# A change to a kernel

A Trainium2 kernel in raw Bass. Each change is traced through the code before it is run; then its result is given, and at the end why.

## The inputs

From the reference program:

~~~python
kernel_name = 'mk_lm_tower_d2_tok_ids1024_r4_046d5b'
~~~

The reference program's inputs, by name, type and shape:

~~~text
x: int32 [4, 512]
L0_tok_tok_emb: float32 [50257, 256]
L0_tok_pos_emb: float32 [5000, 256]
L0_tok_W_in: float32 [4, 1024, 256]
L0_tok_conv_w: float32 [4, 512, 1, 4]
L0_tok_conv_b: float32 [4, 512]
L0_tok_W_B: float32 [4, 64, 512]
L0_tok_W_C: float32 [4, 512, 64]
L0_tok_D_vec: float32 [4, 512]
L0_tok_W_out: float32 [4, 256, 512]
L0_tok_ln_g: float32 [4, 256]
L0_tok_ln_b: float32 [4, 256]
L0_attn_in_proj_w: float32 [256, 1024]
L0_attn_conv_w: float32 [512, 1, 4]
L0_attn_conv_b: float32 [512]
L0_attn_x_proj_w: float32 [512, 33]
L0_attn_dt_w: float32 [512]
L0_attn_dt_b: float32 [512]
L0_attn_A_log: float32 [512, 16]
L0_attn_D: float32 [512]
L0_attn_out_proj_w: float32 [512, 256]
L0_ffn_slot_query: float32 [1, 16, 256]
L0_ffn_d_Wq: float32 [256, 256]
L0_ffn_d_Wk: float32 [256, 256]
L0_ffn_d_Wv: float32 [256, 256]
L0_ffn_d_Wo: float32 [256, 256]
L0_ffn_d_bq: float32 [256]
L0_ffn_d_bk: float32 [256]
L0_ffn_d_bv: float32 [256]
L0_ffn_d_bo: float32 [256]
L0_ffn_c_Wq: float32 [256, 256]
L0_ffn_c_Wk: float32 [256, 256]
L0_ffn_c_Wv: float32 [256, 256]
L0_ffn_c_Wo: float32 [256, 256]
L0_ffn_c_bq: float32 [256]
L0_ffn_c_bk: float32 [256]
L0_ffn_c_bv: float32 [256]
L0_ffn_c_bo: float32 [256]
L0_ffn_e_ln_g: float32 [16, 256]
L0_ffn_e_ln_b: float32 [16, 256]
L0_ffn_e_W1: float32 [16, 256, 1024]
L0_ffn_e_b1: float32 [16, 1024]
L0_ffn_e_Wg: float32 [16, 256, 1024]
L0_ffn_e_bg: float32 [16, 1024]
L0_ffn_e_W2: float32 [16, 1024, 256]
L0_ffn_e_b2: float32 [16, 256]
L1_attn_in_proj_w: float32 [1024, 256]
L1_attn_conv_w: float32 [512, 64, 4]
L1_attn_conv_b: float32 [512]
L1_attn_ln_g: float32 [512]
L1_attn_ln_b: float32 [512]
L1_attn_fc_w: float32 [256, 512]
L1_attn_fc_b: float32 [256]
L1_attn_cproj_w: float32 [512, 256]
L1_attn_cproj_b: float32 [512]
L1_attn_out_w: float32 [256, 512]
L1_ffn_Wg: float32 [8, 256]
L1_ffn_W1: float32 [8, 704, 256]
L1_ffn_W2: float32 [8, 256, 704]
L1_ffn_W3: float32 [8, 704, 256]
~~~

## The kernel

This version passes the check below. Parts that the changes do not touch are left out, as marked.

~~~python
from contextlib import ExitStack
import numpy as np
import concourse.bass as bass
from concourse import mybir
ALU = mybir.AluOpType
ACT = mybir.ActivationFunctionType
F32 = mybir.dt.float32
I32 = mybir.dt.int32
U32 = mybir.dt.uint32
AX = mybir.AxisListType
P = 128
D = 256
KD = D // P
B = 4
T = 512
TT = T // P
INNER = 512
MI = INNER // P
EPS = 1e-5
START = 8
def at(eng, sem, done):
    eng.wait_ge(sem, done + START)
def embed_stage(nc, K, a):
    with ExitStack() as ctx:
# ... lines 25 to 28 left out
        embedded = sem("embedded")
        block = ctx.enter_context(nc.Block())
        h, ident = K["h"], K["ident"]
        @block.sync
        def _(sp):
            sp.dma_start(idx[:, :], a["x"]).then_inc(ids_loaded, 16)
            sp.dma_start(pos[:, :, :], a["pos_emb"][0:T, :].rearrange("(t p) d -> p t d", p=P)).then_inc(pos_loaded, 16)
        @block.gpsimd
        def _(pool):
            pool.memset(ident[:, :], 0.0).then_inc(filled, 1)
            pool.memset(K["ones"][:, :], 1.0).then_inc(filled, 1)
            pool.memset(K["mhalf"][:, :], -0.5).then_inc(filled, 1)
            pool.memset(K["eps"][:, :], EPS).then_inc(filled, 1)
            pool.wait_ge(filled, 1)
            pool.affine_select(out=ident[:, :], in_=ident[:, :], compare_op=ALU.not_equal, fill=1.0,
                               base=0, pattern=[[-1, P]], channel_multiplier=1).then_inc(filled, 1)
            pool.wait_ge(ids_loaded, 16)
            for n in range(B * TT):
                pool.indirect_dma_start(
                    out=h[:, n // TT, n % TT, :], out_offset=None, in_=a["tok_emb"][:, :],
                    in_offset=bass.IndirectOffsetOnAxis(ap=idx[:, n:n + 1].bitcast(U32), axis=0),
# ... lines 50 to 55 stand in the diff
                    dve.wait_ge(rows_gathered, 16 * B * TT)
                dve.tensor_tensor(h[:, b, :, :], h[:, b, :, :], pos[:, :, :], ALU.add).then_inc(embedded, 1)
def token_stage(nc, K, a):
    L, N, DECAY, INP, TAPS = 4, 64, 0.95, 0.05, 4
    with ExitStack() as ctx:
        sem = lambda n: K["sem"](n)
        sb = lambda n, s, d=F32: ctx.enter_context(nc.sbuf_tensor(n, s, d))
        h, ident, bank = K["h"], K["ident"], K["bank"]
        w_in = sb("w_in", [P, KD, 2 * INNER])
# ... lines 65 to 71 left out
        xT = sb("xT", [P, 2, KD, T])
# ... lines 73 to 75 left out
        hs = sb("hs", [N, 2, T])
        yt = sb("yt", [P, 2, T])
        yg = sb("yg", [P, 2, MI, T])
# ... lines 79 to 88 left out
        xT_psum, xT_ready = sem("xT_psum"), sem("xT_ready")
        p_psum, p_tap, p_conv1, p_conv2, p_conv, u_ready = sem("p_psum"), sem("p_tap"), sem("p_conv1"), sem("p_conv2"), sem("p_conv"), sem("u_ready")
        g_psum, g_ready = sem("g_psum"), sem("g_ready")
        bu_psum, hs_ready = sem("bu_psum"), sem("hs_ready")
        y_psum, yt_ready, yg_ready = sem("y_psum"), sem("yt_ready"), sem("yg_ready")
# ... lines 94 to 269 left out
                        pool.tensor_tensor(ve[:, b % 2, :], mv[:, b % 2, :, 1], K["eps"][:, 0:TT], ALU.add).then_inc(veps, 1)
                        at(pool, veps, l * B + b + 1)
                        at(pool, xn_ready, l * B + max(0, b - 1))
                        pool.tensor_tensor(rstd[:, b % 2, :], ve[:, b % 2, :], K["mhalf"][:, 0:TT], ALU.pow).then_inc(rstd_ready, 1)
# ... lines 274 to 288 left out
class Norm:
    def __init__(self, ctx, nc, K, name, banks):
        sem = lambda n: K["sem"](f"{name}_{n}")
        sb = lambda n, s: ctx.enter_context(nc.sbuf_tensor(f"{name}_{n}", s, F32))
        self.h, self.ident, self.K = K["h"], K["ident"], K
# ... lines 294 to 296 left out
        self.xn, self.xT = sb("xn", [P, TT, D]), sb("xT", [P, KD, T])
        self.stats, self.var, self.veps, self.rstd_ready = sem("stats"), sem("var"), sem("veps"), sem("rstd_ready")
        self.xn_ready, self.xT_psum, self.xT_ready = sem("xn_ready"), sem("xT_psum"), sem("xT_ready")
        self.sems = (self.stats, self.var, self.veps, self.rstd_ready, self.xn_ready, self.xT_psum, self.xT_ready)
    def dve_stats(self, dve, b, hb=None):
        hb = b if hb is None else hb
        for t in range(TT):
            i = dve.bn_stats(self.st[:, t, :], self.h[:, hb, t, :])
        i.then_inc(self.stats, 1)
        at(dve, self.stats, b + 1)
        at(dve, self.veps, b)
        dve.memset(self.spare[:, :], 0.0)
        for t in range(TT):
            i = dve.bn_aggr(self.mv[:, t, :], self.st[:, t, :])
        i.then_inc(self.var, 1)
    def pool_rstd(self, pool, b):
        at(pool, self.var, b + 1)
        at(pool, self.rstd_ready, b)
        pool.tensor_tensor(self.ve[:, :], self.mv[:, :, 1], self.K["eps"][:, 0:TT], ALU.add).then_inc(self.veps, 1)
        at(pool, self.veps, b + 1)
        at(pool, self.xn_ready, b)
        pool.tensor_tensor(self.rstd[:, :], self.ve[:, :], self.K["mhalf"][:, 0:TT], ALU.pow).then_inc(self.rstd_ready, 1)
    def dve_apply(self, dve, b, hb=None):
        hb = b if hb is None else hb
        at(dve, self.rstd_ready, b + 1)
        at(dve, self.xT_psum, b)
        for t in range(TT):
            i = dve.tensor_scalar(self.xn[:, t, :], self.h[:, hb, t, :], self.mv[:, t, 0:1], self.rstd[:, t:t + 1],
                                  ALU.subtract, ALU.mult)
        i.then_inc(self.xn_ready, 1)
    def pe_turn(self, pe, b):
        at(pe, self.xn_ready, b + 1)
        for k in range(KD):
            for t in range(TT):
                mm = pe.transpose(self.banks[k][:, t * P:(t + 1) * P], self.xn[:, t, k * P:(k + 1) * P], self.ident[:, :])
        mm.then_inc(self.xT_psum, 1)
    def act_copy(self, act, b):
        at(act, self.xT_psum, b + 1)
        for k in range(KD):
            i = act.activation(self.xT[:, k, :], self.banks[k][:, :], ACT.Copy)
        i.then_inc(self.xT_ready, 1)
# ... lines 338 to 340 left out
def scan_stage(nc, K, a):
    S, SP2, LIM, SURE = 16, 8, 10000.0, 9000.0
    with ExitStack() as ctx:
# ... lines 344 to 350 stand in the diff
        acc, xc, sz = sb("acc", [P, 2, T]), sb("xc", [P, MI, T]), sb("sz", [P, MI, T])
        pre, soft = sb("pre", [P, MI, T]), sb("soft", [P, MI, T])
        dt, bc = sb("dt", [P, MI, T]), sb("bc", [P, TT, 2 * S])
        dtxT, w = sb("dtxT", [P, TT, INNER]), sb("w", [P, 2, TT, INNER])
# ... lines 355 to 361 stand in the diff
        loaded, neg_a_ready, w_dt_ready = sem("loaded"), sem("neg_a_ready"), sem("w_dt_ready")
        p_psum, p_tap, p_conv1, p_conv2, p_conv, xc_ready = sem("p_psum"), sem("p_tap"), sem("p_conv1"), sem("p_conv2"), sem("p_conv"), sem("xc_ready")
        z_psum, sz_ready = sem("z_psum"), sem("sz_ready")
        bc_psum, bc_ready, raw_psum = sem("bc_psum"), sem("bc_ready"), sem("raw_psum")
        pre_ready, abs_ready, exp_ready, ln_ready, dt_ready, dtx_ready = (
            sem("pre_ready"), sem("abs_ready"), sem("exp_ready"), sem("ln_ready"), sem("dt_ready"), sem("dtx_ready"))
        dtxT_psum, dtxT_ready = sem("dtxT_psum"), sem("dtxT_ready")
        w_pool, w_act, dA_ready, dBx_psum, hs_ready, hsT_psum, y_zero, y_added = (
            sem("w_pool"), sem("w_act"), sem("dA_ready"), sem("dBx_psum"), sem("hs_ready"), sem("hsT_psum"), sem("y_zero"), sem("y_added"))
        yT_psum, y2_ready, yg_ready, o_psum, h_ready = sem("yT_psum"), sem("y2_ready"), sem("yg_ready"), sem("o_psum"), sem("h_ready")
        block = ctx.enter_context(nc.Block())
        @block.sync
        def _(sp):
            start(sp, *nm.sems, absmax_psum, bnd, absmax_ready, allmax_ready, clips_ready, p_psum, p_tap, p_conv1, p_conv2, p_conv, xc_ready, z_psum, sz_ready, bc_psum, bc_ready, raw_psum,
                  pre_ready, abs_ready, exp_ready, ln_ready, dt_ready, dtx_ready, dtxT_psum, dtxT_ready, w_pool, w_act, dA_ready,
                  dBx_psum, hs_ready, hsT_psum, y_zero, y_added, yT_psum, y2_ready, yg_ready, o_psum, h_ready)
            for to, src in ((w_in[:, :, :], a["s2_in"]), (w_x[:, :, :], a["s2_x"]), (w_out[:, :, :], a["s2_out"]),
                            (par[:, :], a["s2_par"]), (a_log[:, :, :], a["s2_alog"])):
                sp.dma_start(to, src).then_inc(loaded, 16)
        @block.tensor
# ... lines 382 to 391 stand in the diff
                        mm = pe.matmul(bank[2 + m % 2][:, :], w_in[:, k, m * P:(m + 1) * P], nm.xT[:, k, :], start=(k == 0), stop=(k == KD - 1))
                    mm.then_inc(p_psum, 1)
                    at(pe, sz_ready, b * MI + m)
                    for k in range(KD):
                        mm = pe.matmul(bank[4][:, :], w_in[:, k, INNER + m * P:INNER + (m + 1) * P], nm.xT[:, k, :], start=(k == 0), stop=(k == KD - 1))
                    mm.then_inc(z_psum, 1)
                at(pe, xc_ready, (b + 1) * MI)
                for k in range(MI):
                    mm = pe.matmul(bank[6][:, :], w_dt[:, k, :], xc[:, k, :], start=(k == 0), stop=(k == MI - 1))
                mm.then_inc(raw_psum, 1)
                for t in range(TT):
# ... lines 403 to 436 stand in the diff
                        mm = pe.transpose(bank[c][:, t * P:(t + 1) * P], y[:, t, c * P:(c + 1) * P], ident[:, :])
                    mm.then_inc(yT_psum, 1)
                at(pe, yg_ready, (b + 1) * MI)
                for g in range(2):
                    for t in range(2):
                        for k in range(MI):
                            mm = pe.matmul(bank[4 + g][:, t * D:(t + 1) * D], yg[:, k, (2 * g + t) * P:(2 * g + t + 1) * P], w_out[:, k, :],
# ... lines 444 to 446 left out
        def _(act):
            act.wait_ge(loaded, 80)
# ... lines 449 to 456 stand in the diff
                for m in range(MI):
# ... lines 458 to 462 left out
                    act.activation(sz[:, m, :], bank[4][:, :], ACT.Silu).then_inc(sz_ready, 1)
# ... lines 464 to 466 left out
                for m in range(MI):
                    at(act, pre_ready, b * MI + m + 1)
# ... lines 469 to 471 left out
                    act.activation(soft[:, m, :], soft[:, m, :], ACT.Exp, scale=-1.0).then_inc(exp_ready, 1)
# ... lines 473 to 478 stand in the diff
                with act.Fori(0, SP2) as j:
                    at(act, bc_ready, b + 1)
                    at(act, dt_ready, (b + 1) * MI)
                    at(act, dtxT_ready, (b + 1) * TT)
                    for p in range(2):
                        at(act, hs_ready, b * (S * MI) + j * (2 * MI) + (p - 1) * MI)
                        for c in range(MI):
                            act.activation(dA[:, p, c, :], dt[:, c, :], ACT.Exp, scale=neg_a[:, c, :][:, bass.ds(j * 2 + p, 1)]).then_inc(dA_ready, 1)
                        at(act, dBx_psum, b * (S * MI) + j * (2 * MI) + (p - 1) * MI)
                        for t in (2, 3):
                            act.activation(w[:, p, t, :], dtxT[:, t, :], ACT.Copy, scale=bc[:, t, :][:, bass.ds(j * 2 + p, 1)]).then_inc(w_act, 1)
        @block.vector
        def _(dve):
            dve.wait_ge(loaded, 80)
            dve.tensor_scalar(a_log[:, :, :], a_log[:, :, :], -6.0, 6.0, ALU.max, ALU.min).then_inc(neg_a_ready, 1)
            for k in range(MI):
                dve.tensor_scalar(w_dt[:, k, :], K["ones"][:, :], w_x[:, k, 0:1], None, ALU.mult).then_inc(w_dt_ready, 1)
            dve.wait_ge(neg_a_ready, 2)
            dve.tensor_reduce(a_inv[:, :], neg_a[:, :, :], AX.X, ALU.min).then_inc(w_dt_ready, 1)
            dve.wait_ge(w_dt_ready, MI + 1)
# ... lines 499 to 507 stand in the diff
                        at(dve, got, b * MI + m + 1)
                        dve.scalar_tensor_tensor(acc[:, m % 2, i:T], pb[:, 0:T - i], par[:, 4 * m + 3 - i:4 * m + 4 - i],
                                                 acc[:, m % 2, i:T], ALU.mult, ALU.add).then_inc(done, 1)
                at(dve, yg_ready, b * MI)
                for m in range(MI):
                    at(dve, raw_psum, b + 1)
# ... lines 514 to 533 stand in the diff
                dve.tensor_tensor(bound[:, :], allmax[0:1, 0:1], allmax[0:1, 1:2], ALU.mult).then_inc(clips_ready, 1)
                at(dve, clips_ready, b * 2 + 1)
                dve.tensor_scalar(clips[:, :], bound[:, :], SURE, None, ALU.is_le).then_inc(clips_ready, 1)
# ... lines 537 to 572 stand in the diff
                    dve.tensor_tensor(hb, bank[4 + g][:, :], hb, ALU.add).then_inc(h_ready, 1)
# ... lines 574 to 581 stand in the diff
                    for p in range(2):
# ... lines 583 to 589 stand in the diff
def slot_stage(nc, K, a):
    H, NS, F = 16, 16, 1024
    HS, R, KF = H * NS, B * NS, F // P
    G, GW = 4, 32
    NQ = NS // G
    with ExitStack() as ctx:
        sem = lambda n: K["sem"]("s3_" + n)
        sb = lambda n, s, d=F32: ctx.enter_context(nc.sbuf_tensor("s3_" + n, s, d))
        h, ident, bank = K["h"], K["ident"], K["bank"]
        nm = Norm(ctx, nc, K, "s3n", (bank[0], bank[1]))
# ... lines 600 to 607 left out
        qh, qblk, md, sbias = sb("qh", [P, KD, NS]), sb("qblk", [P, KD, HS]), sb("md", [P, KD, HS]), sb("sbias", [P, 2])
        mx, top, nb, sm, rs = (sb(n, [P, 2]) for n in ("mx", "top", "nb", "sm", "rs"))
        pr, prT, gT = sb("pr", [P, 2, T]), sb("prT", [P, TT, HS]), sb("gT", [P, KD, HS])
        own, att, attb = sb("own", [P, KD, HS]), sb("att", [P, B, KD, NS]), sb("attb", [P, KD, R])
        o, qbo, st, mv, ve, rstd, on, og, ob = (sb("o", [R, D]), sb("qbo", [R, D]), sb("st", [R, 6]), sb("mv", [R, 2]), sb("ve", [R, 1]),
                                               sb("rstd", [R, 1]), sb("on", [R, D]), sb("og", [R, D]), sb("ob", [R, D]))
        oT, hT, oTb, o2T = (sb(n, [P, KD, NS, B]) for n in ("oT", "hT", "oTb", "o2T"))
# ... lines 615 to 623 stand in the diff
        bias_zero, hx_ready, ugT_psum, ugT_ready, yx_ready, yT_psum = sem("bias_zero"), sem("hx_ready"), sem("ugT_psum"), sem("ugT_ready"), sem("yx_ready"), sem("yT_psum")
        mask1, masked, setup_pe, setup_dve, qblk_ready = sem("mask1"), sem("masked"), sem("setup_pe"), sem("setup_dve"), sem("qblk_ready")
# ... lines 626 to 630 left out
        u_psum, pre_ready, silu_ready, ug_ready, y_psum, o2_ready = (sem(n) for n in ("u_psum", "pre_ready", "silu_ready", "ug_ready", "y_psum", "o2_ready"))
# ... lines 632 to 643 left out
        def _(sp):
# ... lines 645 to 655 left out
            with sp.Fori(0, NQ) as q:
                at(sp, pre_ready, q * 4)
                for g in range(G):
                    sp.dma_start(e_bias[GW * g:GW * g + B, :], a["s3_bias"][bass.ds(q * G + g, 1), :].broadcast_to([B, 2 * F])).then_inc(bias_loaded, 16)
# ... lines 660 to 843 left out
                dve.tensor_scalar(bqw[:, k, :], K["ones"][:, :], cols[:, k, 3:4], None, ALU.mult)
# ... lines 845 to 947 left out
        def _(pool):
# ... lines 949 to 951 left out
            pool.tensor_tensor(ve[:, :], mv[:, 1:2], K["eps"][0:R, 0:1], ALU.add).then_inc(jpool, 1)
            pool.wait_ge(jpool, 1)
            pool.tensor_tensor(rstd[:, :], ve[:, :], K["mhalf"][0:R, 0:1], ALU.pow).then_inc(jpool, 1)
# ... lines 955 to 962 left out
def conv_stage(nc, K, a):
    TAPS, H1 = 4, T + 3
    with ExitStack() as ctx:
        sem = lambda n: K["sem"]("s4_" + n)
        sb = lambda n, s, d=F32: ctx.enter_context(nc.sbuf_tensor("s4_" + n, s, d))
        h, ident, bank = K["h"], K["ident"], K["bank"]
        nm = Norm(ctx, nc, K, "s4n", (bank[0], bank[1]))
        w_in, w_cv, w_fc, w_cp, w_out = (sb("w_in", [P, KD, 2 * INNER]), sb("w_cv", [P, MI, TAPS, P]), sb("w_fc", [P, MI, D]),
                                         sb("w_cp", [P, KD, INNER]), sb("w_out", [P, MI, D]))
        par = sb("par", [P, 4 * MI + KD])
        hc, sg, r = sb("hc", [P, MI, H1]), sb("sg", [P, MI, T]), sb("r", [P, MI, T])
# ... lines 974 to 976 left out
        p_psum, hc_ready, g_psum, sg_ready, cv_psum, r_ready = (sem(n) for n in ("p_psum", "hc_ready", "g_psum", "sg_ready", "cv_psum", "r_ready"))
        rT_psum, stats, var, veps, rstd_ready, rn_ready = (sem(n) for n in ("rT_psum", "stats", "var", "veps", "rstd_ready", "rn_ready"))
        rnT_psum, rnT_ready, f_psum, f_ready, cp_psum, r2_ready, o_psum, h_ready = (
            sem(n) for n in ("rnT_psum", "rnT_ready", "f_psum", "f_ready", "cp_psum", "r2_ready", "o_psum", "h_ready"))
        block = ctx.enter_context(nc.Block())
        @block.sync
        def _(sp):
            start(sp, *nm.sems, p_psum, hc_ready, g_psum, sg_ready, cv_psum, r_ready, rT_psum, stats, var, veps, rstd_ready, rn_ready,
# ... lines 985 to 992 left out
        @block.tensor
# ... lines 994 to 1029 stand in the diff
                    mm.then_inc(rnT_psum, 1)
                at(pe, rnT_ready, b * MI + MI)
# ... lines 1032 to 1041 left out
                at(pe, r2_ready, b * MI + MI)
# ... lines 1043 to 1046 left out
                    mm.then_inc(o_psum, 1)
# ... lines 1048 to 1062 stand in the diff
                    act.activation(rnT[:, c, :], bank[4 + c][:, :], ACT.Identity, bias=par[:, 8 + c:9 + c], scale=par[:, 4 + c:5 + c]).then_inc(rnT_ready, 1)
                for m in range(KD):
                    at(act, f_psum, b * KD + m + 1)
                    at(act, cp_psum, b * MI)
                    act.activation(f[:, m, :], bank[m][:, :], ACT.Silu, bias=par[:, 16 + m:17 + m]).then_inc(f_ready, 1)
        @block.vector
        def _(dve):
# ... lines 1070 to 1079 stand in the diff
                for t in range(TT):
# ... lines 1081 to 1094 left out
                for m in range(MI):
                    at(dve, cp_psum, b * MI + m + 1)
                    dve.scalar_tensor_tensor(r2[:, m, :], bank[2 + m % 2][:, :], par[:, 12 + m:13 + m], r[:, m, :], ALU.add, ALU.add).then_inc(r2_ready, 1)
                for g in range(2):
                    at(dve, o_psum, b * 2 + g + 1)
                    hb = h[:, b, 2 * g:2 * g + 2, :].rearrange("p t d -> p (t d)")
# ... lines 1101 to 1108 stand in the diff
                at(pool, veps, b + 1)
                at(pool, rn_ready, b * TT)
                pool.tensor_tensor(rstd[:, :], ve[:, :], K["mhalf"][:, 0:TT], ALU.pow).then_inc(rstd_ready, 1)
def expert_stage(nc, K, a, out):
    E, F, TOK = 8, 704, B * T
    NTT = TOK // P
    NT = (2 * TOK + E * (P - 1)) // P
    U = 3
# ... lines 1117 to 1119 left out
    with ExitStack() as ctx:
        sem = lambda n: K["sem"]("s5_" + n)
        sb = lambda n, s, d=F32: ctx.enter_context(nc.sbuf_tensor("s5_" + n, s, d))
        h, ident, bank = K["h"], K["ident"], K["bank"]
        X = nc.dram_tensor("expert_inputs", (NT * P, D), F32, kind="Internal").ap()
# ... lines 1125 to 1255 left out
        xt, xT = sb("xt", [P, U, D]), sb("xT", [P, U, KD, P])
# ... lines 1257 to 1379 left out
        G = 4
        yg = sb("yg", [P, G, 2, D])
        gathered, added, out_written = [sem(f"gathered{g}") for g in range(G)], sem("added"), sem("out_written")
        with nc.Block() as block:
            @block.gpsimd
            def _(pool):
                for t in range(NTT):
                    if t >= G:
                        pool.wait_ge(added, 2 * (t - G + 1))
                    for k in range(2):
                        pool.indirect_dma_start(out=yg[:, t % G, k, :], out_offset=None, in_=Y[:, :],
                                                in_offset=bass.IndirectOffsetOnAxis(ap=slots[:, k, t:t + 1].bitcast(U32), axis=0)).then_inc(gathered[t % G], 16)
            @block.vector
            def _(dve):
                for t in range(NTT):
                    dve.wait_ge(gathered[t % G], 32 * (t // G + 1))
                    for k in range(2):
                        ht = h[:, t // TT, t % TT, :]
                        dve.scalar_tensor_tensor(ht, yg[:, t % G, k, :], wts[:, k, t:t + 1], ht, ALU.mult, ALU.add).then_inc(added, 1)
                        dve.wait_ge(added, 2 * t + k + 1)
            @block.sync
            def _(sp):
                for b in range(B):
                    sp.wait_ge(added, 2 * TT * (b + 1))
                    sp.dma_start(out[b].rearrange("(t p) d -> p t d", p=P), h[:, b, :, :]).then_inc(out_written, 16)
                sp.wait_ge(out_written, 16 * B)
def write_out(nc, K, out):
# ... lines 1407 to 1418 stand in the diff
            made.append(nc.alloc_semaphore(name))
            return made[-1]
        K["sem"] = new_semaphore
        for stage in (embed_stage, token_stage, scan_stage, slot_stage, conv_stage):
            stage(nc, K, a)
            nc.clear_and_free_semaphores(made)
            nc.all_engine_barrier()
            made.clear()
        expert_stage(nc, K, a, out)
def kernel(**inputs):
    import concourse.bacc as _bacc
    from concourse.bass_utils import run_bass_kernel_spmd as _run
    i = {k: np.asarray(v) for k, v in inputs.items()}
    L = 4
# ... lines 1433 to 1492 left out
~~~

## The check

Each version is built for the chip and then run in the instruction-level simulator with its race detector on. The run must end, and the outputs must be finite and agree with the reference within bounds. A version can fail by a data race, a semaphore race, a deadlock, NaN or inf, wrong values, a read of memory that it has not written, or a refusal by the build. The simulator fills memory that was never written with NaN and refuses most reads of bytes that still belong to an earlier tile. The race detector takes semaphore waits and drains, with what follows from them, as order. Queue order serves between TensorE's matmuls and transposes, except in the row-tile case below; on another engine it does not order a compute instruction's write after an earlier compute instruction's read, whatever the distance. It also counts as data races, when nothing orders them, two engines on one PSUM bank and 32-partition quadrant, reads included; two matmuls from different row tiles of one tiling mode into one bank and quadrant; and two Pool instructions in which different Q7 cores both read or both write the same 16 partitions, the cores being counted from each operand's start partition. A wait on an engine's compute instruction covers its earlier compute instructions. Most reads of SBUF or PSUM bytes last written under another tensor's name are refused, padding included.

## Change 1, to the kernel above

~~~diff
--- before.py
+++ after.py
@@ -50,6 +50,7 @@
                 ).then_inc(rows_gathered, 16)
         @block.vector
         def _(dve):
+            dve.memset(h[:, B, :, :], 0.0).then_inc(embedded, 1)
             dve.wait_ge(pos_loaded, 16)
             for b in range(B):
                 if b == 0:
@@ -344,7 +345,7 @@
         sem = lambda n: K["sem"]("s2_" + n)
         sb = lambda n, s, d=F32: ctx.enter_context(nc.sbuf_tensor("s2_" + n, s, d))
         h, ident, bank = K["h"], K["ident"], K["bank"]
-        nm = Norm(ctx, nc, K, "s2n", (bank[0], bank[1]))
+        nm = Norm(ctx, nc, K, "s2n", (bank[4], bank[6]))
         w_in, w_x, w_dt, w_out = sb("w_in", [P, KD, 2 * INNER]), sb("w_x", [P, MI, 33]), sb("w_dt", [P, MI, P]), sb("w_out", [P, MI, D])
         par = sb("par", [P, 16 + 4 * MI])
         a_log, neg_a = sb("a_log", [P, MI, S]), sb("neg_a", [P, MI, S])
@@ -355,7 +356,7 @@
         dA, hs, y = sb("dA", [P, 2, MI, T]), sb("hs", [P, 2, MI, T]), sb("y", [P, TT, INNER])
         dtx, y2 = soft, pre
         yg = sb("yg", [P, MI, T])
-        a_inv, absmax, allmax, bound, clips = sb("a_inv", [P, MI]), sb("absmax", [P, 2]), sb("allmax", [1, 2]), sb("bound", [1, 1]), sb("clips", [1, 1], I32)
+        a_inv, xmax, dtmax, reach, absmax, allmax, bound, clips = sb("a_inv", [P, MI]), sb("xmax", [P, MI]), sb("dtmax", [P, MI]), sb("reach", [P, MI]), sb("absmax", [P, 2]), sb("allmax", [1, 2]), sb("bound", [1, 1]), sb("clips", [1, 1], I32)
         step_sum = sb("step_sum", [P, 1])
         absmax_psum = sem("absmax_psum")
         bnd, absmax_ready, allmax_ready, clips_ready = sem("bnd"), sem("absmax_ready"), sem("allmax_ready"), sem("clips_ready")
@@ -382,10 +383,10 @@
         def _(pe):
             pe.wait_ge(loaded, 80)
             pe.wait_ge(w_dt_ready, MI)
+            nm.pe_turn(pe, 0)
             with pe.Fori(0, B) as b:
+                at(pe, nm.xT_ready, b + 1)
                 at(pe, h_ready, b * 2)
-                nm.pe_turn(pe, b)
-                at(pe, nm.xT_ready, b + 1)
                 for m in range(MI):
                     at(pe, p_conv, b * MI + max(0, m - 1))
                     for k in range(KD):
@@ -403,34 +404,45 @@
                     for k in range(MI):
                         mm = pe.matmul(bank[5][:, t * 2 * S:(t + 1) * 2 * S], xc[:, k, t * P:(t + 1) * P], w_x[:, k, 1:33], start=(k == 0), stop=(k == MI - 1))
                 mm.then_inc(bc_psum, 1)
-                at(pe, absmax_ready, (b + 1) * 2)
-                for i in range(2):
-                    mm = pe.transpose(bank[7][0:1, i * P:(i + 1) * P], absmax[:, i:i + 1], ident[:, :])
-                mm.then_inc(absmax_psum, 1)
+                at(pe, pre_ready, (b + 1) * MI)
+                at(pe, sz_ready, (b + 1) * MI)
+                nm.pe_turn(pe, b + 1)
                 at(pe, dtx_ready, (b + 1) * MI)
                 for t in range(TT):
                     for k in range(MI):
                         mm = pe.transpose(bank[t][:, k * P:(k + 1) * P], dtx[:, k, t * P:(t + 1) * P], ident[:, :])
                     mm.then_inc(dtxT_psum, 1)
-                with pe.Fori(0, SP2) as j:
-                    at(pe, dtxT_ready, (b + 1) * TT)
-                    at(pe, bc_ready, b + 1)
-                    at(pe, pre_ready, (b + 1) * MI)
-                    for p in range(2):
-                        at(pe, w_pool, b * (2 * S) + j * 4 + 2 * p + 2)
-                        at(pe, w_act, b * (2 * S) + j * 4 + 2 * p + 2)
+                at(pe, absmax_ready, (b + 1) * 2)
+                for i in range(2):
+                    mm = pe.transpose(bank[7][0:1, i * P:(i + 1) * P], absmax[:, i:i + 1], ident[:, :])
+                mm.then_inc(absmax_psum, 1)
+                def turn_input(p, s):
+                    at(pe, w_pool, b * (2 * S) + s * 2 + 2)
+                    at(pe, w_act, b * (2 * S) + s * 2 + 2)
+                    for c in range(MI):
+                        at(pe, hs_ready, b * (S * MI) + (s - 1) * MI + c + 1)
+                        for t in range(TT):
+                            mm = pe.transpose(bank[c][:, t * P:(t + 1) * P], w[:, p, t, c * P:(c + 1) * P], ident[:, :])
+                        mm.then_inc(dBx_psum, 1)
+                def turn_state(p, s):
+                    at(pe, hs_ready, b * (S * MI) + (s + 1) * MI)
+                    for t in range(TT):
+                        at(pe, y_added, b * (S * TT) + (s - 1) * TT + t + 1)
                         for c in range(MI):
-                            at(pe, hs_ready, b * (S * MI) + j * (2 * MI) + (p - 1) * MI + c + 1)
-                            for t in range(TT):
-                                mm = pe.transpose(bank[c][:, t * P:(t + 1) * P], w[:, p, t, c * P:(c + 1) * P], ident[:, :])
-                            mm.then_inc(dBx_psum, 1)
-                    for p in range(2):
-                        at(pe, hs_ready, b * (S * MI) + j * (2 * MI) + (p + 1) * MI)
-                        for t in range(TT):
-                            at(pe, y_added, b * (S * TT) + j * (2 * TT) + (p - 1) * TT + t + 1)
-                            for c in range(MI):
-                                mm = pe.transpose(bank[4 + t][:, c * P:(c + 1) * P], hs[:, p, c, t * P:(t + 1) * P], ident[:, :])
-                            mm.then_inc(hsT_psum, 1)
+                            mm = pe.transpose(bank[4 + t][:, c * P:(c + 1) * P], hs[:, p, c, t * P:(t + 1) * P], ident[:, :])
+                        mm.then_inc(hsT_psum, 1)
+                at(pe, dtxT_ready, (b + 1) * TT)
+                at(pe, bc_ready, b + 1)
+                at(pe, nm.xT_ready, b + 2)
+                turn_input(0, 0)
+                with pe.Fori(0, SP2 - 1) as j:
+                    turn_input(1, 2 * j + 1)
+                    turn_state(0, 2 * j)
+                    turn_input(0, 2 * j + 2)
+                    turn_state(1, 2 * j + 1)
+                turn_input(1, S - 1)
+                turn_state(0, S - 2)
+                turn_state(1, S - 1)
                 at(pe, y_added, (b + 1) * (S * TT))
                 for c in range(MI):
                     for t in range(TT):
@@ -449,8 +461,8 @@
             act.wait_ge(neg_a_ready, 1)
             act.activation(neg_a[:, :, :], a_log[:, :, :], ACT.Exp).then_inc(neg_a_ready, 1)
             act.wait_ge(neg_a_ready, 3)
+            nm.act_copy(act, 0)
             with act.Fori(0, B) as b:
-                nm.act_copy(act, b)
                 def silu_x(m):
                     at(act, p_conv, b * MI + m + 1)
                     act.activation(xc[:, m, :], acc[:, m % 2, :], ACT.Silu).then_inc(xc_ready, 1)
@@ -473,6 +485,7 @@
                 for m in range(MI):
                     at(act, exp_ready, b * MI + m + 1)
                     act.activation(soft[:, m, :], soft[:, m, :], ACT.Ln, bias=1.0).then_inc(ln_ready, 1)
+                nm.act_copy(act, b + 1)
                 for t in range(TT):
                     at(act, dtxT_psum, b * TT + t + 1)
                     act.activation(dtxT[:, t, :], bank[t][:, :], ACT.Copy).then_inc(dtxT_ready, 1)
@@ -499,9 +512,12 @@
             dve.reciprocal(a_inv[:, :], a_inv[:, :]).then_inc(w_dt_ready, 1)
             dve.wait_ge(w_dt_ready, MI + 2)
             dve.tensor_scalar(neg_a[:, :, :], neg_a[:, :, :], -1.0, None, ALU.mult).then_inc(neg_a_ready, 1)
+            nm.dve_stats(dve, 0)
+            nm.dve_apply(dve, 0)
+            dve.memset(y[:, :, :], 0.0).then_inc(y_zero, 1)
             with dve.Fori(0, B) as b:
-                nm.dve_stats(dve, b)
-                nm.dve_apply(dve, b)
+                nm.dve_stats(dve, b + 1)
+                nm.dve_apply(dve, b + 1)
                 for m in range(MI):
                     pb = bank[2 + m % 2]
                     for i, got, done in ((1, p_tap, p_conv1), (2, p_conv1, p_conv2), (3, p_conv2, p_conv)):
@@ -514,20 +530,22 @@
                     dve.tensor_scalar(pre[:, m, :], bank[6][:, :], par[:, 20 + m:21 + m], par[:, 24 + m:25 + m], ALU.mult, ALU.add).then_inc(pre_ready, 1)
                 at(dve, bc_psum, b + 1)
                 dve.tensor_copy(bc[:, :, :].rearrange("p t s -> p (t s)"), bank[5][:, 0:TT * 2 * S]).then_inc(bc_ready, 1)
+                dve.tensor_reduce(xmax[:, :], xc[:, :, :], AX.X, ALU.max, apply_absolute_value=True).then_inc(bnd, 1)
+                at(dve, bc_ready, b + 1)
+                dve.tensor_reduce(absmax[:, 1:2], bc[:, :, 0:S], AX.XY, ALU.max, apply_absolute_value=True).then_inc(absmax_ready, 1)
                 for m in range(MI):
                     at(dve, ln_ready, b * MI + m + 1)
                     dve.scalar_tensor_tensor(dt[:, m, :], pre[:, m, :], 0.0, soft[:, m, :], ALU.max, ALU.add).then_inc(dt_ready, 1)
                 for m in range(MI):
                     at(dve, dt_ready, b * MI + m + 1)
                     dve.tensor_tensor(dtx[:, m, :], dt[:, m, :], xc[:, m, :], ALU.mult).then_inc(dtx_ready, 1)
-                at(dve, yT_psum, b * MI)
-                for m in range(MI):
-                    dve.scalar_tensor_tensor(y[:, m, :], dt[:, m, :], a_inv[:, m:m + 1], xc[:, m, :], ALU.add, ALU.mult).then_inc(bnd, 1)
-                at(dve, bnd, (b + 1) * MI)
-                dve.tensor_reduce(absmax[:, 0:1], y[:, :, :].rearrange("p t s -> p (t s)"), AX.X, ALU.max, apply_absolute_value=True).then_inc(absmax_ready, 1)
-                dve.tensor_reduce(absmax[:, 1:2], bc[:, :, 0:S], AX.XY, ALU.max, apply_absolute_value=True).then_inc(absmax_ready, 1)
-                at(dve, absmax_ready, b * 2 + 1)
-                dve.memset(y[:, :, :], 0.0).then_inc(y_zero, 1)
+                dve.tensor_reduce(dtmax[:, :], dt[:, :, :], AX.X, ALU.max).then_inc(bnd, 1)
+                at(dve, bnd, b * 4 + 2)
+                dve.tensor_tensor(reach[:, :], dtmax[:, :], a_inv[:, :], ALU.add).then_inc(bnd, 1)
+                at(dve, bnd, b * 4 + 3)
+                dve.tensor_tensor(dtmax[:, :], reach[:, :], xmax[:, :], ALU.mult).then_inc(bnd, 1)
+                at(dve, bnd, (b + 1) * 4)
+                dve.tensor_reduce(absmax[:, 0:1], dtmax[:, :], AX.X, ALU.max).then_inc(absmax_ready, 1)
                 at(dve, absmax_psum, b + 1)
                 dve.tensor_reduce(allmax[:, :], bank[7][0:1, 0:2 * P].rearrange("p (i c) -> p i c", i=2), AX.X, ALU.max).then_inc(allmax_ready, 1)
                 at(dve, allmax_ready, b + 1)
@@ -537,36 +555,54 @@
                 at(dve, clips_ready, b * 2 + 2)
                 dve.memset(nm.spare[:, :], 0.0)
                 sure = dve.value_load(clips[0:1, 0:1], min_val=0, max_val=1)
-                with dve.Fori(0, SP2) as j:
-                    for p in range(2):
-                        for c in range(MI):
-                            def operands():
-                                at(dve, hsT_psum, b * (S * TT) + j * (2 * TT))
-                                at(dve, dA_ready, b * (S * MI) + j * (2 * MI) + p * MI + c + 1)
-                                at(dve, dBx_psum, b * (S * MI) + j * (2 * MI) + p * MI + c + 1)
-                            with dve.If(sure == 1):
-                                operands()
-                                dve.tensor_tensor_scan(hs[:, p, c, :], dA[:, p, c, :], bank[c][:, :], 0.0, ALU.mult, ALU.add).then_inc(hs_ready, 1)
-                            with dve.Else():
-                                operands()
-                                dve.tensor_scalar(hs[:, p, c, 0:1], bank[c][:, 0:1], -LIM, LIM, ALU.max, ALU.min)
-                                with dve.Fori(0, T - 1) as n:
-                                    dve.drain()
-                                    dve.scalar_tensor_tensor(step_sum[:, :], dA[:, p, c, bass.ds(n + 1, 1)], hs[:, p, c, bass.ds(n, 1)],
-                                                             bank[c][:, bass.ds(n + 1, 1)], ALU.mult, ALU.add)
-                                    dve.drain()
-                                    dve.tensor_scalar(hs[:, p, c, bass.ds(n + 1, 1)], step_sum[:, :], -LIM, LIM, ALU.max, ALU.min)
-                                dve.drain().then_inc(hs_ready, 1)
-                    for p in range(2):
-                        at(dve, y_zero, b + 1)
-                        at(dve, y_added, b * (S * TT) + j * (2 * TT) + p * TT)
-                        for t in range(TT):
-                            at(dve, hsT_psum, b * (S * TT) + j * (2 * TT) + p * TT + t + 1)
-                            dve.scalar_tensor_tensor(y[:, t, :], bank[4 + t][:, :], bc[:, t, :][:, bass.ds(j * 2 + (S + p), 1)],
-                                                     y[:, t, :], ALU.mult, ALU.add).then_inc(y_added, 1)
+                def ready(s, c):
+                    at(dve, dA_ready, b * (S * MI) + s * MI + c + 1)
+                    at(dve, dBx_psum, b * (S * MI) + s * MI + c + 1)
+                    at(dve, hsT_psum, b * (S * TT) + (s - 1) * TT)
+                def scan(p, s):
+                    for c in range(MI):
+                        ready(s, c)
+                        dve.tensor_tensor_scan(hs[:, p, c, :], dA[:, p, c, :], bank[c][:, :], 0.0, ALU.mult, ALU.add).then_inc(hs_ready, 1)
+                def clipped_scan(p, s):
+                    for c in range(MI):
+                        ready(s, c)
+                        dve.tensor_scalar(hs[:, p, c, 0:1], bank[c][:, 0:1], -LIM, LIM, ALU.max, ALU.min)
+                        with dve.Fori(0, T - 1) as n:
+                            dve.drain()
+                            dve.scalar_tensor_tensor(step_sum[:, :], dA[:, p, c, bass.ds(n + 1, 1)], hs[:, p, c, bass.ds(n, 1)],
+                                                     bank[c][:, bass.ds(n + 1, 1)], ALU.mult, ALU.add)
+                            dve.drain()
+                            dve.tensor_scalar(hs[:, p, c, bass.ds(n + 1, 1)], step_sum[:, :], -LIM, LIM, ALU.max, ALU.min)
+                        dve.drain().then_inc(hs_ready, 1)
+                def add_y(s):
+                    at(dve, y_zero, b + 1)
+                    at(dve, y_added, b * (S * TT) + s * TT)
+                    for t in range(TT):
+                        at(dve, hsT_psum, b * (S * TT) + s * TT + t + 1)
+                        factor = bc[:, t, S + s:S + s + 1] if isinstance(s, int) else bc[:, t, :][:, bass.ds(s + S, 1)]
+                        dve.scalar_tensor_tensor(y[:, t, :], bank[4 + t][:, :], factor, y[:, t, :], ALU.mult, ALU.add).then_inc(y_added, 1)
+                def states(scan):
+                    scan(0, 0)
+                    with dve.Fori(0, SP2 - 1) as j:
+                        scan(1, 2 * j + 1)
+                        add_y(2 * j)
+                        scan(0, 2 * j + 2)
+                        add_y(2 * j + 1)
+                    scan(1, S - 1)
+                    add_y(S - 2)
+                    add_y(S - 1)
+                with dve.If(sure == 1):
+                    states(scan)
+                with dve.Else():
+                    states(clipped_scan)
                 for c in range(MI):
                     at(dve, yT_psum, b * MI + c + 1)
                     dve.scalar_tensor_tensor(y2[:, c, :], xc[:, c, :], par[:, 28 + c:29 + c], bank[c][:, :], ALU.mult, ALU.add).then_inc(y2_ready, 1)
+                for c in (1, 3):
+                    at(dve, y2_ready, b * MI + c + 1)
+                    dve.tensor_tensor(yg[:, c, :], y2[:, c, :], sz[:, c, :], ALU.mult).then_inc(yg_ready, 1)
+                at(dve, yT_psum, (b + 1) * MI)
+                dve.memset(y[:, :, :], 0.0).then_inc(y_zero, 1)
                 for g in range(2):
                     at(dve, o_psum, b * 2 + g + 1)
                     hb = h[:, b, 2 * g:2 * g + 2, :].rearrange("p t d -> p (t d)")
@@ -574,8 +610,9 @@
                 at(dve, h_ready, (b + 1) * 2)
         @block.gpsimd
         def _(pool):
+            nm.pool_rstd(pool, 0)
             with pool.Fori(0, B) as b:
-                nm.pool_rstd(pool, b)
+                nm.pool_rstd(pool, b + 1)
                 with pool.Fori(0, SP2) as j:
                     at(pool, bc_ready, b + 1)
                     at(pool, dtxT_ready, (b + 1) * TT)
@@ -583,7 +620,7 @@
                         at(pool, dBx_psum, b * (S * MI) + j * (2 * MI) + (p - 1) * MI)
                         for t in (0, 1):
                             pool.tensor_tensor(w[:, p, t, :], dtxT[:, t, :], bc[:, t, :][:, bass.ds(j * 2 + p, 1)].broadcast_to([P, INNER]), ALU.mult).then_inc(w_pool, 1)
-                for c in range(MI):
+                for c in (0, 2):
                     at(pool, y2_ready, b * MI + c + 1)
                     at(pool, o_psum, b * 2)
                     pool.tensor_tensor(yg[:, c, :], y2[:, c, :], sz[:, c, :], ALU.mult).then_inc(yg_ready, 1)
@@ -615,9 +652,10 @@
         hx = sb("hx", [P, KD, G, GW])
         pre, ug, ugT, yx = sb("pre", [P, 2 * F]), sb("ug", [P, F]), sb("ugT", [P, KF, G * GW]), sb("yx", [P, D])
         kc, vc = sb("kc", [P, KD, B, NS]), sb("vc", [P, KD, B, NS])
-        kblk, vblk, mb, rb, vw = sb("kblk", [P, KD, HS]), sb("vblk", [P, KD, HS]), sb("mb", [P, KD, HS]), sb("rb", [P, HS]), sb("vw", [P, 2, D])
+        mb, rb, vw = sb("mb", [P, KD, HS]), sb("rb", [P, HS]), sb("vw", [P, 2, D])
         by_tile = lambda x: x.rearrange("p (t s) -> p t s", t=TT)
         cm, cs, cr = sb("cm", [P, TT * H]), sb("cs", [P, TT * H]), sb("cr", [P, TT * H])
+        kblk, vblk = gT, own
         sc, cp = by_tile(pr[:, :, :].rearrange("p g t -> p (g t)")), prT
         ce, cd, cpT = by_tile(ug[:, :]), by_tile(ugT[:, :, :].rearrange("p f c -> p (f c)")), pre[:, 0:2 * T].rearrange("p (g t) -> p g t", g=2)
         loaded, bias_loaded, W1_loaded, Wg_loaded, W2_loaded = sem("loaded"), sem("bias_loaded"), sem("W1_loaded"), sem("Wg_loaded"), sem("W2_loaded")
@@ -994,36 +1032,41 @@
         def _(pe):
             pe.wait_ge(loaded, 16 * 7)
             pe.wait_ge(zeroed, 2)
-            with pe.Fori(0, B) as b:
-                at(pe, f_ready, b * KD)
-                nm.pe_turn(pe, b)
+            def project(b):
                 at(pe, nm.xT_ready, b + 1)
                 for m in range(MI):
                     at(pe, hc_ready, b * MI + m - 1)
-                    at(pe, r2_ready, b * MI)
                     for k in range(KD):
-                        mm = pe.matmul(bank[2 + m % 2][:, :], w_in[:, k, m * P:(m + 1) * P], nm.xT[:, k, :], start=(k == 0), stop=(k == KD - 1))
+                        mm = pe.matmul(bank[5 + m % 2][:, :], w_in[:, k, m * P:(m + 1) * P], nm.xT[:, k, :], start=(k == 0), stop=(k == KD - 1))
                     mm.then_inc(p_psum, 1)
                     at(pe, sg_ready, b * MI + m)
-                    at(pe, rnT_ready, b * MI)
                     for k in range(KD):
                         mm = pe.matmul(bank[4][:, :], w_in[:, k, INNER + m * P:INNER + (m + 1) * P], nm.xT[:, k, :], start=(k == 0), stop=(k == KD - 1))
                     mm.then_inc(g_psum, 1)
+            nm.pe_turn(pe, 0)
+            project(0)
+            with pe.Fori(0, B) as b:
                 for m in range(MI):
-                    at(pe, hc_ready, b * MI + m + 1)
                     at(pe, r_ready, b * MI + m - 1)
-                    if m < 2:
+                    if m == 0:
+                        at(pe, hc_ready, b * MI + MI)
                         at(pe, h_ready, b * 2)
                     for j in range(TAPS):
                         mm = pe.matmul(bank[5 + m % 2][:, :], w_cv[:, m, j, :], hc[:, m, j:j + T], start=(j == 0), stop=(j == TAPS - 1))
                     mm.then_inc(cv_psum, 1)
+                at(pe, f_ready, b * KD)
+                nm.pe_turn(pe, b + 1)
                 at(pe, r_ready, b * MI + MI)
+                at(pe, nm.xT_ready, b + 2)
+                at(pe, r2_ready, b * MI)
                 for t in range(TT):
                     for c in range(MI):
                         mm = pe.transpose(bank[t][:, c * P:(c + 1) * P], r[:, c, t * P:(t + 1) * P], ident[:, :])
                     mm.then_inc(rT_psum, 1)
+                project(b + 1)
                 at(pe, rn_ready, b * TT + TT)
-                at(pe, sg_ready, b * MI + MI)
+                at(pe, hc_ready, (b + 2) * MI)
+                at(pe, sg_ready, (b + 2) * MI)
                 for c in range(MI):
                     for t in range(TT):
                         mm = pe.transpose(bank[4 + c][:, t * P:(t + 1) * P], rn[:, t, c * P:(c + 1) * P], ident[:, :])
@@ -1048,15 +1091,19 @@
         @block.scalar
         def _(act):
             act.wait_ge(loaded, 16 * 7)
-            with act.Fori(0, B) as b:
-                nm.act_copy(act, b)
+            def projected(b):
                 for m in range(MI):
                     at(act, p_psum, b * MI + m + 1)
                     at(act, cv_psum, b * MI)
-                    act.activation(hc[:, m, TAPS - 1:H1], bank[2 + m % 2][:, :], ACT.Copy).then_inc(hc_ready, 1)
+                    act.activation(hc[:, m, TAPS - 1:H1], bank[5 + m % 2][:, :], ACT.Copy).then_inc(hc_ready, 1)
                     at(act, g_psum, b * MI + m + 1)
                     at(act, r_ready, b * MI)
                     act.activation(sg[:, m, :], bank[4][:, :], ACT.Silu).then_inc(sg_ready, 1)
+            nm.act_copy(act, 0)
+            projected(0)
+            with act.Fori(0, B) as b:
+                nm.act_copy(act, b + 1)
+                projected(b + 1)
                 for c in range(MI):
                     at(act, rnT_psum, b * MI + c + 1)
                     at(act, f_psum, b * KD)
@@ -1070,10 +1117,14 @@
             dve.memset(w_cv[:, :, :, :], 0.0).then_inc(zeroed, 1)
             dve.memset(hc[:, :, 0:TAPS - 1], 0.0).then_inc(zeroed, 1)
             dve.wait_ge(loaded, 16 * 7)
+            nm.dve_stats(dve, 0)
+            nm.dve_apply(dve, 0)
             with dve.Fori(0, B) as b:
-                nm.dve_stats(dve, b)
-                nm.dve_apply(dve, b)
                 for m in range(MI):
+                    if m == 0:
+                        nm.dve_stats(dve, b + 1)
+                    if m == 1:
+                        nm.dve_apply(dve, b + 1)
                     at(dve, cv_psum, b * MI + m + 1)
                     at(dve, sg_ready, b * MI + m + 1)
                     dve.scalar_tensor_tensor(r[:, m, :], bank[5 + m % 2][:, :], par[:, m:m + 1], sg[:, m, :], ALU.add, ALU.mult).then_inc(r_ready, 1)
@@ -1101,8 +1152,9 @@
                     dve.tensor_tensor(hb, bank[6 + g][:, :], hb, ALU.add).then_inc(h_ready, 1)
         @block.gpsimd
         def _(pool):
+            nm.pool_rstd(pool, 0)
             with pool.Fori(0, B) as b:
-                nm.pool_rstd(pool, b)
+                nm.pool_rstd(pool, b + 1)
                 at(pool, var, b + 1)
                 at(pool, rstd_ready, b)
                 pool.tensor_tensor(ve[:, :], mv[:, :, 1], K["eps"][:, 0:TT], ALU.add).then_inc(veps, 1)
@@ -1407,12 +1459,12 @@
     with nc.semaphore("out_written") as out_written, nc.Block() as block:
         @block.sync
         def _(sp):
-            sp.dma_start(out.rearrange("b (t p) d -> p b t d", p=P), K["h"][:, :, :, :]).then_inc(out_written, 16)
+            sp.dma_start(out.rearrange("b (t p) d -> p b t d", p=P), K["h"][:, 0:B, :, :]).then_inc(out_written, 16)
             sp.wait_ge(out_written, 16)
 def program(nc, a, out):
     with ExitStack() as ctx:
         sb = lambda n, s, d=F32: ctx.enter_context(nc.sbuf_tensor(n, s, d))
-        K = {"h": sb("h", [P, B, TT, D]), "ident": sb("ident", [P, P]), "ones": sb("ones", [P, P]), "mhalf": sb("mhalf", [P, 16]), "eps": sb("eps", [P, 16]),
+        K = {"h": sb("h", [P, B + 1, TT, D]), "ident": sb("ident", [P, P]), "ones": sb("ones", [P, P]), "mhalf": sb("mhalf", [P, 16]), "eps": sb("eps", [P, 16]),
              "bank": [ctx.enter_context(nc.psum_tensor(f"bank{i}", [P, 512], F32)) for i in range(8)]}
         made = []
         def new_semaphore(name):
~~~

### Trace

1. Hunks, in order.
   - Embed: DVE memset of `h[:, B, :, :]`, incrementing `embedded`.
   - Scan setup: norm banks move from 0,1 to 4,6; new `xmax`, `dtmax`, `reach` [P, 4].
   - Scan PE: norm turn one batch ahead, absmax transpose moved, `turn_input`/`turn_state` software-pipelined.
   - Scan ACT: `act_copy(b + 1)` after Ln.
   - Scan DVE: stats/apply ahead, new bound, `y` memset moved, one If around all states, DVE takes `yg` c=1,3.
   - Scan Pool: `pool_rstd(b + 1)`, `yg` c=0,2.
   - Slot: `kblk, vblk = gT, own`.
   - Conv: projection and norm one batch ahead, banks 2,3 become 5,6.
   - write_out slices `0:B`; `h` has B+1 entries.

2. Who writes `h[:, 4]` before it is read? At b=3, `dve_stats(dve, b + 1)` reads h[:, 4]. The embed memset wrote it under the same name, and gathers touch only n // TT = 0..3. A stage barrier follows. Its variance is 0, and adding EPS keeps rstd finite. Index 4 is inside the 5 entries.

3. Norm handshakes. Before the loop stats=9, var=9, xn_ready=9 (START 8). In trip b=0, `dve_stats(1)` writes `st`; `dve_apply(0)` had waited on rstd_ready, hence on var. Can bn_aggr overwrite `mv` while apply(0) reads it on the same queue? `at(dve, self.stats, b + 1)` waits for 10, an increment made after apply(0), so it covers that read. `xn` is protected by xT_psum >= 9, from the preamble's `pe_turn(pe, 0)`. Pool waits xn_ready 9 before rewriting rstd. Trips b=2 and b=3 keep the same offsets; the last turn is number 4.

4. Scan banks 4 and 6. `pe_turn(pe, b + 1)` writes them after `pre_ready` (b+1)*4 (bank 6 read) and `sz_ready` (b+1)*4 (bank 4 read). ACT copies them out, and PE waits `nm.xT_ready` b+2 before any turn_state into banks 4..7. `nm.xT` is rewritten only after xT_psum b+2, which follows batch b's projection matmuls on PE. The next z matmul into bank 4 has `h_ready` b*2 and xT_ready. Bank 7 is read for allmax before any scan increments hs_ready, and turn_state waits hs_ready, so it is covered.

5. Can the pipelined states deadlock? PE issues I0, I1, S0, I2, S1, ..., I15, S14, S15; DVE issues scan0, scan1, add0, scan2, add1, ..., scan15, add14, add15. I1 on bank c needs hs_ready c+1, from scan0. scan2 needs hsT_psum 4, from S0, issued before I2. S1 needs y_added t+1 from add0, issued before scan2. Middle, s=8: scan8 needs hsT_psum 28, that is S0..S6, and PE issues S6 before I8. Last: S15 needs y_added from add14, which DVE issues after scan15. Next batch, s=0: hsT_psum b*64-4 covers state 14, the previous user of hs slot 0. The ACT and Pool two-slot waits are unchanged and match. No cycle.

6. Both If branches make 64 hs_ready and 64 y_added increments. The clipped branch drains between dependent steps. In `add_y` the greatest register index is 13+16 within 32, and 14, 15 are static slices.

7. New bound. xmax makes bnd b*4+1; xc is covered through raw_psum, since PE waited xc_ready. dtmax makes +2, reach +3, the product into dtmax +4, with a wait between each. Is rewriting dtmax safe after reach read it? The wait for b*4+3 closes it. Per channel, (max dt + a_inv) * max|x| is at least the old quantity, so choosing the unclipped path stays sound. `absmax` gets two increments, and PE waits for both. Its rewrite next batch follows absmax_psum. PE now demands dtx_ready first, and DVE makes dtx before needing absmax_psum.

8. `y` memset. The preamble gives y_zero 9, waited as b+1 at b=0. In the loop it follows `at(dve, yT_psum, (b + 1) * MI)`, after PE has read all of y and, through PE's y_added wait, after DVE's own reads. Batch 1 waits for 10.

9. `yg` split. Two engines increment yg_ready, but the printed waits ask for b*MI or (b+1)*MI, complete totals. Pool cannot start the next batch's yg before that batch's y2_ready. DVE writes yg[1], yg[3] after the previous trip's o_psum wait. sz reaches DVE through PE's sz_ready wait and hsT_psum. Both multiplies have SBUF operands only. y2's reuse as `pre` follows DVE's yg_ready b*4.

10. Conv, b=0: `project(0)` fills hc/sg through banks 5,6,4. Convolution waits hc_ready 4 and h_ready 0, then `pe_turn(1)` writes banks 0,1 after f_ready 0. rT into banks 0..3 waits xT_ready 2 and r2_ready 0. `project(1)` overwrites banks 5,6 after r_ready 4 and bank 4 after the earlier copies. ACT overwrites hc after cv_psum 4 and sg after r_ready 4. rnT into banks 4..7 waits hc_ready and sg_ready 8. At b=3 the totals are 20, and `projected(4)` supplies them. For b>=1, bank 4's rnT reads closed with `rnT_ready` in the preceding trip, and bank 6's output read with h_ready.

11. Does DVE's order close in conv? stats(b+1) before r0 and apply(b+1) before r1 need only Pool's rstd and xT_psum b+1, both independent of the current convolution. PE conv m=2 needs r_ready 1, then the turn needs xn_ready b+2. Pool does pool_rstd(b+1) before its second normalisation. No cycle. DVE's r rewrite follows o_psum, which follows r2's read.

12. Space and the slot alias. `h` grows 4 KiB per partition; kblk and vblk free 2*2*256*4 = 4 KiB in the slot stage. The other stages' totals cannot be formed. The uses of kblk, vblk, gT and own are left out, so their lifetimes are undecided; the shapes [P, KD, HS] match.

13. The riskiest new access is the norm turn into banks 4 and 6 during scan; `at(pe, nm.xT_ready, b + 2)` before turn_input closes it. Nothing printed fails; the residual risk is the slot alias and space. A pass is forecast.

Verdict before the run: it passes the check (chance of passing: 77 in 100).

### Result

The version passed the check.

## Why change 1 passed

A near version failed with a data race:

~~~text
RaceCondition: Single-core race (core 0)
READ(s2_bc) without proper synchronization with prior op WRITE(s2_bc) which is DVE instruction #570, but this READ is only synchronized with DVE instructions through #565.
Prior Instruction I-2145 : DVE TensorCopy wait:S[s2_bc_psum]>=R[DVE_tmp_2085] out=[dt.float32@s2_bc_set:[[128, 128], [1, 128]]] in=[dt.float32@bank5_set:[[512, 128], [1, 128]]]  update:S[s2_bc_ready]++1
Current Instruction I-2147 : DVE TensorReduce out=[dt.float32@s2_absmax_set+1:[[2, 128], [1, 1]]] in=[dt.float32@s2_bc_set:[[128, 128], [32, 4], [1, 16]]] op=AluOpType.max axis=AxisListType.XY apply_absolute_value=True  update:S[s2_absmax_ready]++1
~~~

From that version to this one (the hunks that bear on the fault; 6 others are left out):

~~~diff
--- before.py
+++ after.py
@@ -532,4 +532,5 @@
                 dve.tensor_copy(bc[:, :, :].rearrange("p t s -> p (t s)"), bank[5][:, 0:TT * 2 * S]).then_inc(bc_ready, 1)
                 dve.tensor_reduce(xmax[:, :], xc[:, :, :], AX.X, ALU.max, apply_absolute_value=True).then_inc(bnd, 1)
+                at(dve, bc_ready, b + 1)
                 dve.tensor_reduce(absmax[:, 1:2], bc[:, :, 0:S], AX.XY, ALU.max, apply_absolute_value=True).then_inc(absmax_ready, 1)
                 for m in range(MI):
~~~

The easiest place to break was the early `absmax[:, 1:2]` reduce. It reads `bc[:, :, 0:S]` soon after DVE's own `tensor_copy` into `bc`. Only the `xmax` reduce stands between them, and it waits on nothing. The line `at(dve, bc_ready, b + 1)` makes DVE wait for the copy's increment.

The near version lacks that line. Its message names the pair: I-2145 TensorCopy writes `s2_bc` as DVE instruction #570, and I-2147 TensorReduce reads it while synchronized only through #565.

The kernel before the change needed no such line. Its reduce came after `at(dve, bnd, (b + 1) * MI)`, a wait on later DVE instructions, which covers the earlier copy.

The deciding rule comes from the task's checker description and the message: queue order on DVE does not order a read after a write, only a wait or drain does. The Trainium skill's VectorE page likewise says the pipeline flush does not make a same-engine read-after-write safe. It also reports that one intervening DVE op removed the stale read in its measurements, and the `xmax` reduce is such an op. Harm from the near version on a chip is therefore unclear, and not run there.

Six other hunks, not printed, also separate the versions, but the message names only `s2_bc`.

The trace in hindsight. Steps 3 to 11 carried the pass with waits that recount correctly, such as hsT_psum 28 for s=8 and 20 for the last projected totals. The decisive place was missed: step 7 follows xmax, dtmax, reach and the waits for absmax, yet never asks who orders the read of `bc` after its copy, and step 1 does not list `at(dve, bc_ready, b + 1)`. Step 13 named banks 4 and 6 as riskiest; the near run failed at `s2_bc`. Step 12 rested on left-out lines for the `gT`/`own` alias and the space total; the pass settles both for build and simulator.

To carry over. When a reduction moves earlier on the Vector queue, check each operand it reads for a semaphore wait or an explicit drain that covers that operand's writer, because the wait that covered it at the old position may stay behind.
